# Cross-attention with residual, then a quantised ternary-weight GELU feed-forward block

A Trainium2 kernel in raw Bass, and a series of changes to it. Each change is traced through the code, then its result is given.

The kernel runs five hand-written engine queues; `step(b)` overlaps the attention of batch a = b + 1 with the feed-forward of batch b, over U = 16 units of four groups by four row tiles. Tensor does the projections, scores, transposes and feed-forward products in eight PSUM banks. Scalar does exponentials, GELU and many PSUM evacuations, vector does layer-norm statistics, masking, maxima and quantisation, gpsimd does powers, softmax normalisation and rounding, and sync moves data to and from HBM. The first step has no feed-forward and instead quantises and transposes the two weight matrices piece by piece. Every ordering between queues is a counting semaphore; those listed in `per` are awaited at batch times that value plus an offset, the others at a plain count.

## The inputs

The reference program's inputs, by name, type and shape:

~~~text
x: float32 [8, 512, 512]
ctx_1024: float32 [8, 120, 512]
mask_Bx1xSxS2_ik1: int32 [8, 1, 512, 120]
L0_xattn_wq: float32 [512, 512]
L0_xattn_bq: float32 [512]
L0_xattn_wk: float32 [512, 512]
L0_xattn_bk: float32 [512]
L0_xattn_wv: float32 [512, 512]
L0_xattn_bv: float32 [512]
L0_xattn_wo: float32 [512, 512]
L0_xattn_bo: float32 [512]
L0_ffn_w1: float32 [2048, 512]
L0_ffn_b1: float32 [2048]
L0_ffn_w2: float32 [512, 2048]
L0_ffn_b2: float32 [512]
~~~

## The kernel

This version passes the check below.

~~~python
from contextlib import ExitStack
import concourse.bass as bass
from concourse import mybir
ALU = mybir.AluOpType
ACT = mybir.ActivationFunctionType
F32 = mybir.dt.float32
F32R = mybir.dt.float32r
BF16 = mybir.dt.bfloat16
I32 = mybir.dt.int32
AX_X = mybir.AxisListType.X
P = 128
LN_EPS = 1e-5
RMS_EPS = 1e-5
QUANT_FLOOR = 1e-5
QMAX = 127.0
MASKED_SCORE = 1e-9
MAGIC = 12582912.0
def xattn_bitffn_kernel(nc, x, ctx_in, mask, wq, bq, wk, bk, wv, bv, wo, bo, w1, b1, w2, b2, out):
    NB, S, D = x.shape
    S2 = ctx_in.shape[1]
    F = w1.shape[0]
    HD = 32
    HG = P // HD
    G = D // P
    T = S // P
    KD = D // P
    KF = F // P
    U = G * T
    CH = 512
    FC = F // CH
    GK = HG * S2
    SCALE = float(HD) ** -0.5
    assert S == CH and D == CH and GK <= CH and T == G and FC == 4 and KF == 16
    with ExitStack() as stack:
        def sb(name, shape, dt=F32):
            return stack.enter_context(nc.sbuf_tensor(name, shape, dt))
        def psum(name, shape, dt=F32):
            return stack.enter_context(nc.psum_tensor(name, shape, dt))
        def sem(name):
            return stack.enter_context(nc.semaphore(name))
        ident = sb("ident", [P, P])
        ident_b = sb("ident_b", [P, P], BF16)
        neg_half = sb("neg_half", [P, T])
        masked_c = sb("masked_c", [P, 1])
        bq_col = sb("bq_col", [P, G])
        bk_col = sb("bk_col", [P, G])
        bv_col = sb("bv_col", [P, G])
        bo_row = sb("bo_row", [P, D])
        b1_row = sb("b1_row", [P, F])
        b2_row = sb("b2_row", [P, D])
        wq_h = sb("wq_h", [P, KD, D], F32R)
        wq_l = sb("wq_l", [P, KD, D], F32R)
        wo_h = sb("wo_h", [P, KD, D], F32R)
        wo_l = sb("wo_l", [P, KD, D], F32R)
        wk_s = sb("wk_s", [P, KD, D])
        wv_s = sb("wv_s", [P, KD, D])
        w1T = sb("w1T", [P, KD, F], BF16)
        w2T = sb("w2T", [P, KF, D], BF16)
        w_abs = sb("w_abs", [P, 2, 4])
        w_mean = sb("w_mean", [P, 2])
        w_inv = sb("w_inv", [P, 2])
        w_deq = sb("w_deq", [P, 2])
        hid = sb("hid", [P, 2, F])
        probT = sb("probT", [P, 2, HG, S])
        x2 = sb("x2", [P, T, D])
        xn = sb("xn", [P, T, D])
        xnT_h = sb("xnT_h", [P, KD, S], F32R)
        xnT_l = sb("xnT_l", [P, KD, S], F32R)
        kblk = sb("kblk", [P, G, HG, S2])
        v_s = sb("v_s", [S2, D])
        hidden_key = sb("hidden_key", [P, T, S2], I32)
        qT = sb("qT", [P, G, S])
        ctx_s = qT[0:S2, G - 1]
        prob = sb("prob", [P, 4, GK])
        ctxT = prob[:, 2].rearrange("p (k c) -> p k c", k=KD)
        oT_h = sb("oT_h", [P, G, S], F32R)
        oT_l = sb("oT_l", [P, G, S], F32R)
        nmax = sb("nmax", [P, 4, HG])
        psums = sb("psums", [P, 4, HG])
        pinv = sb("pinv", [P, 4, HG])
        neg_one = sb("neg_one", [P, HG])
        bn1 = sb("bn1", [P, T, 6])
        mv1 = sb("mv1", [P, T, 2])
        veps1 = sb("veps1", [P, T])
        rstd1 = sb("rstd1", [P, T])
        bn2 = sb("bn2", [P, T, 6])
        mv2 = sb("mv2", [P, T, 2])
        ln2 = sb("ln2", [P, 6, T])
        y = sb("y", [P, T, D])
        yq = sb("yq", [P, 4, T])
        y_deq = sb("y_deq", [P, T])
        q_x = sb("q_x", [P, T, D], BF16)
        q_xT = sb("q_xT", [P, KD, P], BF16)
        hs = sb("hs", [P, 7, T])
        h_deq = sb("h_deq", [P, T])
        q_h = sb("q_h", [P, F], BF16)
        q_hT = sb("q_hT", [P, KF, P], BF16)
        ones = q_hT[:, 0:2].rearrange("p k q -> p (k q)").bitcast(F32)
        ps_s = [psum(f"ps_s{i}", [P, CH]) for i in range(3)]
        ps_t = [psum(f"ps_t{i}", [P, CH]) for i in range(2)]
        ps_a = psum("ps_a", [P, CH])
        ps_f = [psum(f"ps_f{i}", [P, CH]) for i in range(2)]
        names = """wq_in wk_in wv_in wo_in piece0_in piece1_in wq_high wq_split wo_high wo_split bias_in bias_col_in x_loaded res_loaded ctx_loaded mask_loaded out0 out1 out2 out3
            consts_pool consts_dve waits_over bias_ready
            w_abs_done w_sum_full w_clipped w_magic wT_full wT_evac w_stats kblk_zero xT_low oT_low
            ln1_part ln1_stats ln1_veps ln1_rstd xn_ready xres_ready hidden_ready
            kv_full ctx_evac k_evac v_evac pt_full pt_evac qo_full qo_evac
            sc_full sc_masked sc_max exp_done inv_ready prob_ready
            wo_full x2_ready ln2_part ln2_stats ln2_math
            y_ready y_abs y_scales y_magic qx_ready x2b2_ready
            f_full f_evac gelu_done sq_done h_abs h_rms h_scales h_magic qh_ready""".split()
        s = {n: sem(n) for n in names}
        per = dict(x_loaded=16, res_loaded=16, ctx_loaded=16, mask_loaded=16, out0=16, out1=16, out2=16, out3=16,
                   ln1_part=T, ln1_stats=T, ln1_veps=1, ln1_rstd=1, xn_ready=T, xres_ready=T, hidden_ready=1,
                   kv_full=3, ctx_evac=1, k_evac=1, v_evac=1, pt_full=KD + U, pt_evac=KD + U, qo_full=2 * G, qo_evac=2 * G, xT_low=KD, oT_low=G,
                   sc_full=U, sc_masked=U, sc_max=U, exp_done=U, inv_ready=U, prob_ready=U,
                   wo_full=T, x2_ready=T, ln2_part=T, ln2_stats=T, ln2_math=7,
                   y_ready=T, y_abs=T, y_scales=6, y_magic=T, qx_ready=T, x2b2_ready=T,
                   f_full=8 * T, f_evac=8 * T, gelu_done=T, sq_done=T, h_abs=T, h_rms=2 * T, h_scales=4 * T,
                   h_magic=T, qh_ready=T)
        credit = dict(f_evac=2, qh_ready=2)
        def wait(eng, name, batch, k):
            v = batch * per[name] + (k + credit.get(name, 0))
            if not isinstance(v, int) or v > 0:
                eng.wait_ge(s[name], v)
        def wait_apart(eng, name, batch, k):
            v = batch * per[name] + (k + credit.get(name, 0))
            if isinstance(v, int):
                eng.wait_ge(s[name], v)
            else:
                eng.wait_ge(s[name], v).then_inc(s["waits_over"], 1)
        LAG = 3
        QO = [("q", 0), ("q", 1), ("q", 2), ("o", 0), ("q", 3), ("o", 1), ("o", 2), ("o", 3)]
        FU = []
        for t in range(T + 1):
            if t < T:
                FU += [("xT", t, 0)] + [("z", t, c) for c in range(FC)]
            if t > 0:
                FU += [("hT", t - 1, 0), ("hT", t - 1, 1), ("y", t - 1, 0)]
        x_v = x.rearrange("b (t p) d -> b p t d", p=P)
        w1_v = w1.rearrange("(j c p) d -> j p c d", p=P, c=KF // 4)
        w2_v = w2.rearrange("(j p) f -> j p f", p=P)
        WP = 4
        mask_v = mask.rearrange("b o (t p) k -> (b o) p t k", p=P)
        out_v = out.rearrange("b (t p) d -> b t p d", p=P)
        block = stack.enter_context(nc.Block())
        @block.sync
        def _(sp):
            sp.dma_start(xn[:], x_v[0]).then_inc(s["x_loaded"], 16)
            sp.dma_start(ctx_s, ctx_in[0]).then_inc(s["ctx_loaded"], 16)
            sp.dma_start(y[:], wq.rearrange("(k p) n -> p k n", p=P)).then_inc(s["wq_in"], 16)
            for v, dst in ((bq, bq_col), (bk, bk_col), (bv, bv_col)):
                sp.dma_start(dst[:], v.rearrange("(g p) -> p g", p=P), allow_slow_non_contiguous=True
                             ).then_inc(s["bias_col_in"], 16)
            for name, w, dst in (("wk_in", wk, wk_s), ("wv_in", wv, wv_s)):
                sp.dma_start(dst[:], w.rearrange("(k p) n -> p k n", p=P)).then_inc(s[name], 16)
            sp.dma_start(hidden_key[:], mask_v[0]).then_inc(s["mask_loaded"], 16)
            def load_piece(n):
                if 2 <= n < 2 * WP + 2:
                    sp.wait_ge(s["w_abs_done"], n - 1)
                elif n >= 2:
                    sp.wait_ge(s["wT_full"], 4 * (n - 2 * WP - 1))
                m, j = divmod(n % (2 * WP), WP)
                if m == 0:
                    dst, src = hid[:, n % 2].rearrange("p (c d) -> p c d", d=D), w1_v[j]
                else:
                    dst, src = hid[:, n % 2], w2_v[j]
                sp.dma_start(dst, src).then_inc(s[f"piece{n % 2}_in"], 16)
            load_piece(0)
            load_piece(1)
            sp.wait_ge(s["wq_split"], 1)
            sp.dma_start(y[:], wo.rearrange("(k p) n -> p k n", p=P)).then_inc(s["wo_in"], 16)
            for v, dst in ((bo, bo_row), (b1, b1_row), (b2, b2_row)):
                sp.dma_start(dst[:], v.rearrange("(a d) -> a d", a=1).to_broadcast([P, v.shape[0]])
                             ).then_inc(s["bias_in"], 16)
            sp.dma_start(x2[:], x_v[0]).then_inc(s["res_loaded"], 16)
            def prefetch(a):
                wait(sp, "pt_full", a, KD)
                sp.dma_start(xn[:], x_v[bass.ds(a + 1, 1)].rearrange("a p t d -> (a p) t d")
                             ).then_inc(s["x_loaded"], 16)
            def prefetch_ctx_and_mask(a):
                wait(sp, "sc_full", a, U)
                sp.dma_start(ctx_s, ctx_in[bass.ds(a + 1, 1)].rearrange("a k d -> (a k) d")
                             ).then_inc(s["ctx_loaded"], 16)
                wait(sp, "sc_masked", a, U)
                sp.dma_start(hidden_key[:], mask_v[bass.ds(a + 1, 1)].rearrange("a p t k -> (a p) t k")
                             ).then_inc(s["mask_loaded"], 16)
            def prefetch_residual(a):
                wait(sp, "x2b2_ready", a, T)
                sp.dma_start(x2[:], x_v[bass.ds(a + 1, 1)].rearrange("a p t d -> (a p) t d")
                             ).then_inc(s["res_loaded"], 16)
            def store(b, tiles):
                for t in tiles:
                    wait(sp, "f_evac", b, FU.index(("y", t, 0)) + 1)
                    sp.dma_start(out_v[bass.ds(b, 1), t].rearrange("a p d -> (a p) d"), y[:, t]
                                 ).then_inc(s[f"out{t}"], 16)
            for n in range(2, 2 * WP):
                load_piece(n)
            prefetch(0)
            for n in range(2 * WP, 4 * WP):
                load_piece(n)
            prefetch_ctx_and_mask(0)
            with sp.Fori(0, NB - 2) as b:
                prefetch_residual(b)
                prefetch(b + 1)
                store(b, range(T - 1))
                prefetch_ctx_and_mask(b + 1)
                store(b, (T - 1,))
            prefetch_residual(NB - 2)
            store(NB - 2, range(T))
            store(NB - 1, range(T))
            for t in range(T):
                wait(sp, f"out{t}", NB - 1, 16)
        @block.tensor
        def _(pe):
            def sum_weights():
                pe.wait_ge(s["w_abs_done"], 2 * WP)
                nc.tensor.matmul(ps_f[0][:, 0:2 * WP], ones, w_abs[:].rearrange("p m j -> p (m j)"),
                                 start=True, stop=True).then_inc(s["w_sum_full"], 1)
            def transpose_piece(n):
                m, j = divmod(n, WP)
                pe.wait_ge(s["w_magic"], n + 1)
                for q in range(4):
                    i = 4 * n + q
                    if i >= 2:
                        pe.wait_ge(s["wT_evac"], i - 1)
                    else:
                        pe.wait_ge(s["w_stats"], 1)
                    for c in range(4):
                        col = c * D + q * P if m == 0 else (4 * q + c) * P
                        last = nc.tensor.transpose(ps_f[i % 2][:, c * P:(c + 1) * P], hid[:, n % 2, col:col + P],
                                                   ident[:])
                    last.then_inc(s["wT_full"], 1)
            def product3(bank, k, kinds, last_k):
                for i, (a, b) in enumerate(kinds):
                    last = nc.tensor.matmul(bank, a, b, start=(k == 0 and i == 0), stop=(last_k and i == 2))
                return last
            def f_bank(b, use):
                n = FU.index(use)
                wait(pe, "f_evac", b, n - 1)
                return ps_f[n % 2]
            def ffn_xT(b, t):
                wait(pe, "qx_ready", b, t + 1)
                bank = f_bank(b, ("xT", t, 0))[:].bitcast(BF16)
                for k in range(KD):
                    last = nc.tensor.transpose(bank[:, k * P:(k + 1) * P], q_x[:, t, k * P:(k + 1) * P], ident_b[:])
                last.then_inc(s["f_full"], 1)
            def ffn_up(b, t):
                wait(pe, "f_evac", b, FU.index(("xT", t, 0)) + 1)
                for c in range(FC):
                    bank = f_bank(b, ("z", t, c))
                    for k in range(KD):
                        last = nc.tensor.matmul(bank[:], q_xT[:, k], w1T[:, k, c * CH:(c + 1) * CH],
                                                start=(k == 0), stop=(k == KD - 1))
                    last.then_inc(s["f_full"], 1)
            def ffn_hT(b, t):
                wait(pe, "qh_ready", b, t + 1)
                for j in range(2):
                    bank = f_bank(b, ("hT", t, j))[:].bitcast(BF16)
                    for i in range(8):
                        f = 8 * j + i
                        last = nc.tensor.transpose(bank[:, i * P:(i + 1) * P], q_h[:, f * P:(f + 1) * P],
                                                   ident_b[:])
                    last.then_inc(s["f_full"], 1)
            def ffn_down(b, t):
                wait(pe, "f_evac", b, FU.index(("hT", t, 1)) + 1)
                bank = f_bank(b, ("y", t, 0))
                for f in range(KF):
                    last = nc.tensor.matmul(bank[:], q_hT[:, f], w2T[:, f], start=(f == 0), stop=(f == KF - 1))
                last.then_inc(s["f_full"], 1)
            def ffn_piece(b, u):
                t, piece = divmod(u, 4)
                if piece == 0:
                    ffn_xT(b, t)
                elif piece == 1:
                    ffn_up(b, t)
                elif t > 0 and piece == 2:
                    ffn_hT(b, t - 1)
                elif t > 0:
                    ffn_down(b, t - 1)
            def a_bank_free(a, n):
                wait(pe, "qo_evac", a, n)
                what, g = QO[n - 1]
                if what == "o":
                    wait(pe, "oT_low", a if n >= 1 else a - 1, g + 1)
            def project_q(a, g):
                n = QO.index(("q", g))
                a_bank_free(a, n)
                if g == 0:
                    wait(pe, "xT_low", a, KD)
                for k in range(KD):
                    wh, wl = wq_h[:, k, g * P:(g + 1) * P], wq_l[:, k, g * P:(g + 1) * P]
                    last = product3(ps_a[:], k, ((wh, xnT_h[:, k]), (wh, xnT_l[:, k]), (wl, xnT_h[:, k])),
                                    k == KD - 1)
                last.then_inc(s["qo_full"], 1)
            def transpose_xn(a, blocks):
                wait(pe, "xn_ready", a, T)
                for k in blocks:
                    wait(pe, "pt_evac", a, k - 1)
                    if k >= 2:
                        wait(pe, "xT_low", a, k - 1)
                    for t in range(T):
                        last = nc.tensor.transpose(ps_t[k % 2][:, t * P:(t + 1) * P], xn[:, t, k * P:(k + 1) * P],
                                                   ident[:])
                    last.then_inc(s["pt_full"], 1)
            def before_units(a, first):
                wait(pe, "ctx_loaded", a, 16)
                wait(pe, "x2_ready", a - 1, 2)
                for k in range(KD):
                    last = nc.tensor.transpose(ps_s[2][:, k * S2:(k + 1) * S2], ctx_s[:, k * P:(k + 1) * P],
                                               ident[0:S2, 0:S2])
                last.then_inc(s["kv_full"], 1)
                if first:
                    pe.wait_ge(s["wq_split"], 1)
                project_q(a, 0)
                wait(pe, "ctx_evac", a, 1)
                wait(pe, "x2_ready", a - 1, T)
                if first:
                    pe.wait_ge(s["wk_in"], 16)
                    pe.wait_ge(s["wv_in"], 16)
                for g in range(G):
                    for k in range(KD):
                        last = nc.tensor.matmul(ps_s[0][:, g * S2:(g + 1) * S2], wk_s[:, k, g * P:(g + 1) * P],
                                                ctxT[:, k], start=(k == 0), stop=(k == KD - 1))
                last.then_inc(s["kv_full"], 1)
                for k in range(KD):
                    last = nc.tensor.matmul(ps_s[1][0:S2, :], ctxT[:, k], wv_s[:, k], start=(k == 0),
                                            stop=(k == KD - 1))
                last.then_inc(s["kv_full"], 1)
            def scores(a, u):
                g, t = divmod(u, T)
                if u == 0:
                    wait(pe, "k_evac", a, 1)
                elif u == 1:
                    wait(pe, "v_evac", a, 1)
                elif u >= 3:
                    wait(pe, "exp_done", a, u - 2)
                if t == 0:
                    wait(pe, "qo_evac", a, QO.index(("q", g)) + 1)
                nc.tensor.matmul(ps_s[u % 3][:, 0:GK], qT[:, g, t * P:(t + 1) * P], kblk[:, g],
                                 start=True, stop=True).then_inc(s["sc_full"], 1)
            def transpose_probs(a, u):
                n = KD + u
                wait(pe, "prob_ready", a, u + 1)
                wait(pe, "pt_evac", a, n - 1)
                if u < 2:
                    wait(pe, "xT_low", a, KD)
                for i in range(HG):
                    last = nc.tensor.transpose(ps_t[n % 2][0:S2, i * P:(i + 1) * P],
                                               prob[:, u % 4, i * S2:(i + 1) * S2], ident[:])
                last.then_inc(s["pt_full"], 1)
            def attend(a, g):
                n = QO.index(("o", g))
                a_bank_free(a, n)
                wait(pe, "pt_evac", a, KD + T * (g + 1))
                for i in range(HG):
                    h = g * HG + i
                    last = nc.tensor.matmul(ps_a[i * HD:(i + 1) * HD, :], v_s[:, h * HD:(h + 1) * HD],
                                            probT[0:S2, g % 2, i], start=True, stop=True)
                last.then_inc(s["qo_full"], 1)
            def project_out(a, tiles, first):
                if tiles[0] == 0:
                    wait(pe, "oT_low", a, G)
                    if first:
                        pe.wait_ge(s["wo_split"], 1)
                for t in tiles:
                    if t < 3:
                        wait(pe, "exp_done", a, U - 2 + t)
                    else:
                        wait(pe, "x2_ready", a, t - 2)
                    for k in range(KD):
                        oh, ol = oT_h[:, k, t * P:(t + 1) * P], oT_l[:, k, t * P:(t + 1) * P]
                        last = product3(ps_s[(t + 1) % 3][:], k, ((oh, wo_h[:, k]), (oh, wo_l[:, k]), (ol, wo_h[:, k])),
                                        k == KD - 1)
                    last.then_inc(s["wo_full"], 1)
            def step(b, attention=True, ffn=True, first=False, more=True):
                a = b + 1
                if attention:
                    before_units(a, first)
                for u in range(U):
                    g, t = divmod(u, T)
                    if attention:
                        scores(a, u)
                    if ffn:
                        ffn_piece(b, u)
                    if first and u == U // 2:
                        sum_weights()
                    if first and u > U // 2:
                        transpose_piece(u - U // 2 - 1)
                    if attention:
                        if t == 0 and g + 1 < G:
                            project_q(a, g + 1)
                        if u >= LAG:
                            transpose_probs(a, u - LAG)
                        if t == 3 and g > 0:
                            attend(a, g - 1)
                if first:
                    transpose_piece(2 * WP - 1)
                if attention:
                    for u in range(U - LAG, U):
                        transpose_probs(a, u)
                    if more:
                        transpose_xn(a + 1, (0, 1))
                    attend(a, G - 1)
                    if more:
                        transpose_xn(a + 1, (2, 3))
                if ffn:
                    ffn_hT(b, T - 1)
                if attention:
                    project_out(a, (0,), first)
                if ffn:
                    ffn_down(b, T - 1)
                if attention:
                    project_out(a, (1, 2, 3), first)
            pe.wait_ge(s["consts_pool"], 2)
            pe.wait_ge(s["consts_dve"], 1)
            transpose_xn(0, range(KD))
            step(-1, ffn=False, first=True)
            with pe.Fori(0, NB - 2) as b:
                step(b)
            step(NB - 2, more=False)
            step(NB - 1, attention=False)
        @block.scalar
        def _(act):
            def evac_pt(a, n):
                wait(act, "pt_full", a, n + 1)
                if n < KD:
                    nc.scalar.copy(xnT_h[:, n], ps_t[n % 2][:]).then_inc(s["pt_evac"], 1)
                else:
                    g, t = divmod(n - KD, T)
                    nc.scalar.copy(probT[0:S2, g % 2, :, t * P:(t + 1) * P],
                                   ps_t[n % 2][0:S2, :].rearrange("p (h q) -> p h q", h=HG)
                                   ).then_inc(s["pt_evac"], 1)
            def evac_qo(a, what, g):
                n = QO.index((what, g))
                wait(act, "qo_full", a, n + 1)
                if what == "q":
                    nc.scalar.activation(qT[:, g], ps_a[:], ACT.Identity, bias=bq_col[:, g:g + 1],
                                         scale=SCALE).then_inc(s["qo_evac"], 1)
                else:
                    nc.scalar.activation(oT_h[:, g], ps_a[:], ACT.Identity, bias=bv_col[:, g:g + 1]
                                         ).then_inc(s["qo_evac"], 1)
            def evac_ctx(a):
                wait(act, "kv_full", a, 1)
                nc.scalar.copy(ctxT, ps_s[2][:, 0:KD * S2].rearrange("p (k c) -> p k c", k=KD)
                               ).then_inc(s["ctx_evac"], 1)
            def evac_v(a):
                wait(act, "kv_full", a, 3)
                nc.scalar.copy(v_s[:], ps_s[1][0:S2, :]).then_inc(s["v_evac"], 1)
            def exps(a, u):
                wait(act, "sc_max", a, u + 1)
                for i in range(HG):
                    last = nc.scalar.activation(prob[:, u % 4, i * S2:(i + 1) * S2],
                                                ps_s[u % 3][:, i * S2:(i + 1) * S2], ACT.Exp,
                                                bias=nmax[:, u % 4, i:i + 1], accum_out=psums[:, u % 4, i:i + 1])
                last.then_inc(s["exp_done"], 1)
            def gelu(b, t):
                wait(act, "f_evac", b, FU.index(("z", t, FC - 1)) + 1)
                nc.scalar.activation(hid[:, t % 2], hid[:, t % 2], ACT.Gelu).then_inc(s["gelu_done"], 1)
            def square_h(b, t):
                wait(act, "gelu_done", b, t + 1)
                if t > 0:
                    wait(act, "f_full", b, FU.index(("hT", t - 1, 1)) + 1)
                nc.scalar.activation(q_h[:], hid[:, t % 2], ACT.Square, accum_out=hs[:, 0, t:t + 1]
                                     ).then_inc(s["sq_done"], 1)
            def sum_abs(n):
                act.wait_ge(s[f"piece{n % 2}_in"], 16 * (n // 2 + 1))
                if n:
                    act.wait_ge(s["w_abs_done"], n)
                m, j = divmod(n, WP)
                nc.scalar.activation(q_h[:], hid[:, n % 2], ACT.Abs, accum_out=w_abs[:, m, j:j + 1]
                                     ).then_inc(s["w_abs_done"], 1)
            def evac_piece(n):
                m, j = divmod(n, WP)
                for q in range(4):
                    i = 4 * n + q
                    act.wait_ge(s["wT_full"], i + 1)
                    if m == 0:
                        dst, src = w1T[:, q, j * CH:(j + 1) * CH], ps_f[i % 2][:]
                    else:
                        dst = w2T[:, 4 * q:4 * q + 4, j * P:(j + 1) * P]
                        src = ps_f[i % 2][:].rearrange("p (c d) -> p c d", c=4)
                    nc.scalar.activation(dst, src, ACT.Copy, bias=-MAGIC).then_inc(s["wT_evac"], 1)
            def step(b, attention=True, ffn=True, more=True, first=False):
                a = b + 1
                if attention:
                    evac_ctx(a)
                    evac_qo(a, "q", 0)
                    evac_v(a)
                for u in range(U):
                    g, t = divmod(u, T)
                    if attention:
                        exps(a, u)
                    if ffn and t == 2:
                        gelu(b, g)
                    if ffn and t == 3:
                        square_h(b, g)
                    if first and u < U // 2:
                        sum_abs(u)
                    if first and u == U // 2:
                        act.wait_ge(s["wo_in"], 16)
                        nc.scalar.copy(wo_h[:], y[:]).then_inc(s["wo_high"], 1)
                    if first and u > U // 2:
                        evac_piece(u - U // 2 - 1)
                    if attention:
                        if t == 0 and g + 1 < G:
                            evac_qo(a, "q", g + 1)
                        if u >= LAG:
                            evac_pt(a, KD + u - LAG)
                        if t == 3 and g > 0:
                            evac_qo(a, "o", g - 1)
                if first:
                    evac_piece(2 * WP - 1)
                if attention:
                    for u in range(U - LAG, U):
                        evac_pt(a, KD + u)
                    if more:
                        evac_pt(a + 1, 0)
                        evac_pt(a + 1, 1)
                    evac_qo(a, "o", G - 1)
                    if more:
                        evac_pt(a + 1, 2)
                        evac_pt(a + 1, 3)
            for k in range(KD):
                evac_pt(0, k)
            act.wait_ge(s["wq_in"], 16)
            nc.scalar.copy(wq_h[:], y[:]).then_inc(s["wq_high"], 1)
            act.wait_ge(s["bias_ready"], 1)
            step(-1, ffn=False, first=True)
            with act.Fori(0, NB - 2) as b:
                step(b)
            step(NB - 2, more=False)
            step(NB - 1, attention=False)
        @block.vector
        def _(dve):
            v = nc.vector
            def weight_scales():
                dve.wait_ge(s["w_sum_full"], 1)
                v.tensor_reduce(out=w_mean[:], in_=ps_f[0][:, 0:2 * WP].rearrange("p (m j) -> p m j", m=2), op=ALU.add,
                                axis=AX_X).then_inc(s["w_stats"], 1)
                dve.wait_ge(s["w_stats"], 1)
                v.tensor_scalar(w_mean[:], w_mean[:], 1.0 / (D * F), QUANT_FLOOR, ALU.mult, ALU.max
                                ).then_inc(s["w_stats"], 1)
                dve.wait_ge(s["w_stats"], 2)
                v.reciprocal(w_inv[:], w_mean[:]).then_inc(s["w_stats"], 1)
                v.tensor_scalar(w_deq[:], w_mean[:], 1.0 / QMAX, None, ALU.mult).then_inc(s["w_stats"], 1)
                dve.wait_ge(s["w_stats"], 4)
            def quantize_piece(n):
                m = n // WP
                dve.wait_ge(s[f"piece{n % 2}_in"], 16 * (WP + n // 2 + 1))
                v.tensor_scalar(hid[:, n % 2], hid[:, n % 2], w_inv[:, m:m + 1], 1.0, ALU.mult, ALU.min
                                ).then_inc(s["w_clipped"], 1)
                dve.wait_ge(s["w_clipped"], n + 1)
                v.tensor_scalar(hid[:, n % 2], hid[:, n % 2], -1.0, MAGIC, ALU.max, ALU.add).then_inc(s["w_magic"], 1)
            def xT_low(a, k):
                wait(dve, "pt_evac", a, k + 1)
                v.tensor_tensor(xnT_l[:, k], ps_t[k % 2][:], xnT_h[:, k].bitcast(F32), ALU.subtract
                                ).then_inc(s["xT_low"], 1)
            def oT_low(a, g):
                n = QO.index(("o", g))
                wait(dve, "qo_evac", a, n + 1)
                v.scalar_tensor_tensor(oT_l[:, g], ps_a[:], bv_col[:, g:g + 1], oT_h[:, g].bitcast(F32),
                                       ALU.add, ALU.subtract).then_inc(s["oT_low"], 1)
            def ln1_stats(a, t):
                if t == 0:
                    wait(dve, "x_loaded", a, 16)
                v.bn_stats(out=bn1[:, t], in_=xn[:, t]).then_inc(s["ln1_part"], 1)
                wait_apart(dve, "ln1_part", a, t + 1)
                v.bn_aggr(out=mv1[:, t], in_=bn1[:, t]).then_inc(s["ln1_stats"], 1)
            def ln1_apply(a, t):
                wait(dve, "ln1_rstd", a, 1)
                v.tensor_scalar(xn[:, t], xn[:, t], mv1[:, t, 0:1], rstd1[:, t:t + 1], ALU.subtract, ALU.mult
                                ).then_inc(s["xn_ready"], 1)
            def hide(a):
                wait(dve, "mask_loaded", a, 16)
                v.tensor_scalar(hidden_key[:], hidden_key[:], 0.0, None, ALU.is_equal).then_inc(s["hidden_ready"], 1)
            def evac_k(a):
                wait(dve, "kv_full", a, 2)
                for i in range(HG):
                    r = slice(i * HD, (i + 1) * HD)
                    last = v.tensor_tensor(kblk[r, :, i], ps_s[0][r, 0:G * S2].rearrange("p (g c) -> p g c", g=G),
                                           bk_col[r].unsqueeze(2).to_broadcast([HD, G, S2]), ALU.add)
                last.then_inc(s["k_evac"], 1)
            def softmax_max(a, u):
                g, t = divmod(u, T)
                sc = ps_s[u % 3][:, 0:GK].rearrange("p (h c) -> p h c", h=HG)
                if u == 0:
                    wait(dve, "hidden_ready", a, 1)
                wait_apart(dve, "sc_full", a, u + 1)
                v.copy_predicated(sc, hidden_key[:, t].unsqueeze(1).to_broadcast([P, HG, S2]),
                                  masked_c[:].unsqueeze(2).to_broadcast([P, HG, S2])).then_inc(s["sc_masked"], 1)
                wait(dve, "sc_masked", a, u + 1)
                v.tensor_reduce(out=nmax[:, u % 4], in_=sc, op=ALU.max, axis=AX_X, negate=True
                                ).then_inc(s["sc_max"], 1)
            def residual(a, t):
                wait(dve, "wo_full", a, t + 1)
                wait(dve, "xres_ready", a, t + 1)
                v.tensor_tensor(x2[:, t], ps_s[(t + 1) % 3][:], x2[:, t], ALU.add).then_inc(s["x2_ready"], 1)
                wait(dve, "x2_ready", a, t + 1)
                v.bn_stats(out=bn2[:, t], in_=x2[:, t]).then_inc(s["ln2_part"], 1)
                wait_apart(dve, "ln2_part", a, t + 1)
                v.bn_aggr(out=mv2[:, t], in_=bn2[:, t]).then_inc(s["ln2_stats"], 1)
                wait(dve, f"out{t}", a - 1, 16)
                wait_apart(dve, "ln2_stats", a, t + 1)
                v.tensor_scalar(y[:, t], x2[:, t], mv2[:, t, 0:1], None, ALU.subtract).then_inc(s["y_ready"], 1)
                wait(dve, "y_ready", a, t + 1)
                v.tensor_reduce(out=yq[:, 0, t:t + 1], in_=y[:, t], op=ALU.max, axis=AX_X,
                                apply_absolute_value=True).then_inc(s["y_abs"], 1)
            def x_scales(b):
                wait(dve, "y_abs", b, T)
                wait(dve, "ln2_math", b, 7)
                v.tensor_tensor(yq[:, 1], yq[:, 0], ln2[:, 5], ALU.mult).then_inc(s["y_scales"], 1)
                wait(dve, "y_scales", b, 1)
                v.tensor_scalar(yq[:, 1], yq[:, 1], QUANT_FLOOR, None, ALU.max).then_inc(s["y_scales"], 1)
                wait(dve, "y_scales", b, 2)
                v.reciprocal(yq[:, 2], yq[:, 1]).then_inc(s["y_scales"], 1)
                v.tensor_scalar(y_deq[:], yq[:, 1], w_deq[:, 0:1], None, ALU.mult).then_inc(s["y_scales"], 1)
                wait(dve, "y_scales", b, 4)
                v.tensor_tensor(yq[:, 3], yq[:, 2], ln2[:, 5], ALU.mult).then_inc(s["y_scales"], 1)
                wait(dve, "y_scales", b, 5)
                v.tensor_scalar(yq[:, 3], yq[:, 3], QMAX, None, ALU.mult).then_inc(s["y_scales"], 1)
            def quantize_x(b, tiles):
                wait(dve, "y_scales", b, 6)
                for t in tiles:
                    v.tensor_scalar(y[:, t], y[:, t], yq[:, 3, t:t + 1], MAGIC, ALU.mult, ALU.add
                                    ).then_inc(s["y_magic"], 1)
            def f_bank(b, use):
                n = FU.index(use)
                wait(dve, "f_full", b, n + 1)
                return ps_f[n % 2]
            def evac_xT(b, t):
                bank = f_bank(b, ("xT", t, 0))[:].bitcast(BF16)
                v.tensor_copy(q_xT[:], bank[:, 0:KD * P].rearrange("p (k q) -> p k q", k=KD)
                              ).then_inc(s["f_evac"], 1)
            def evac_up(b, t):
                wait(dve, "qh_ready", b, t - 1)
                for c in range(FC):
                    bank = f_bank(b, ("z", t, c))
                    v.scalar_tensor_tensor(hid[:, t % 2, c * CH:(c + 1) * CH], bank[:], y_deq[:, t:t + 1],
                                           b1_row[:, c * CH:(c + 1) * CH], ALU.mult, ALU.add
                                           ).then_inc(s["f_evac"], 1)
            def abs_h(b, t):
                wait(dve, "gelu_done", b, t + 1)
                v.tensor_reduce(out=hs[:, 3, t:t + 1], in_=hid[:, t % 2], op=ALU.max, axis=AX_X,
                                apply_absolute_value=True).then_inc(s["h_abs"], 1)
            def quantize_h(b, t):
                wait(dve, "h_abs", b, t + 1)
                wait(dve, "h_rms", b, 2 * t + 2)
                v.tensor_scalar(hs[:, 4, t:t + 1], hs[:, 3, t:t + 1], hs[:, 2, t:t + 1], QUANT_FLOOR, ALU.mult, ALU.max
                                ).then_inc(s["h_scales"], 1)
                wait(dve, "h_scales", b, 4 * t + 1)
                v.reciprocal(hs[:, 5, t:t + 1], hs[:, 4, t:t + 1]).then_inc(s["h_scales"], 1)
                v.tensor_scalar(h_deq[:, t:t + 1], hs[:, 4, t:t + 1], w_deq[:, 1:2], None, ALU.mult
                                ).then_inc(s["h_scales"], 1)
                wait(dve, "h_scales", b, 4 * t + 3)
                v.tensor_scalar(hs[:, 6, t:t + 1], hs[:, 5, t:t + 1], hs[:, 2, t:t + 1], QMAX, ALU.mult, ALU.mult
                                ).then_inc(s["h_scales"], 1)
                wait(dve, "h_scales", b, 4 * t + 4)
                wait(dve, "sq_done", b, t + 1)
                v.tensor_scalar(hid[:, t % 2], hid[:, t % 2], hs[:, 6, t:t + 1], MAGIC, ALU.mult, ALU.add
                                ).then_inc(s["h_magic"], 1)
            def evac_hT(b, t):
                for j in range(2):
                    bank = f_bank(b, ("hT", t, j))[:].bitcast(BF16)
                    v.tensor_copy(q_hT[:, 8 * j:8 * j + 8], bank.rearrange("p (k q) -> p k q", k=8)
                                  ).then_inc(s["f_evac"], 1)
            def evac_down(b, t):
                bank = f_bank(b, ("y", t, 0))
                wait(dve, "x2b2_ready", b, t + 1)
                v.scalar_tensor_tensor(y[:, t], bank[:], h_deq[:, t:t + 1], y[:, t], ALU.mult, ALU.add
                                       ).then_inc(s["f_evac"], 1)
            def ffn_piece(b, u):
                t, piece = divmod(u, 4)
                if piece == 0:
                    evac_xT(b, t)
                    if t > 0:
                        quantize_h(b, t - 1)
                elif piece == 1:
                    evac_up(b, t)
                elif piece == 2 and t > 0:
                    evac_hT(b, t - 1)
                elif piece == 3:
                    abs_h(b, t)
                    if t > 0:
                        evac_down(b, t - 1)
            def step(b, attention=True, ffn=True, next_ln=True, first=False):
                a = b + 1
                if attention:
                    hide(a)
                if ffn:
                    x_scales(b)
                if attention:
                    evac_k(a)
                if ffn:
                    quantize_x(b, (0,))
                for u in range(U):
                    if attention:
                        softmax_max(a, u)
                    if ffn and u == 0:
                        quantize_x(b, range(1, T))
                    if ffn:
                        ffn_piece(b, u)
                    if attention and u % T == 3 and u > T:
                        oT_low(a, u // T - 1)
                    if attention and next_ln and 8 <= u < 12:
                        ln1_stats(a + 1, u - 8)
                    if attention and next_ln and 12 <= u < 16:
                        ln1_apply(a + 1, u - 12)
                    if first and u == U // 2:
                        dve.wait_ge(s["wo_high"], 1)
                        v.tensor_tensor(wo_l[:], y[:], wo_h[:].bitcast(F32), ALU.subtract).then_inc(s["wo_split"], 1)
                        weight_scales()
                    if first and u >= U // 2:
                        quantize_piece(u - U // 2)
                if ffn:
                    quantize_h(b, T - 1)
                if attention:
                    if next_ln:
                        xT_low(a + 1, 0)
                        xT_low(a + 1, 1)
                    oT_low(a, G - 1)
                    if next_ln:
                        xT_low(a + 1, 2)
                        xT_low(a + 1, 3)
                if ffn:
                    evac_hT(b, T - 1)
                if attention:
                    residual(a, 0)
                if ffn:
                    evac_down(b, T - 1)
                if attention:
                    for t in range(1, T):
                        residual(a, t)
            v.memset(ones, 1.0).then_inc(s["consts_dve"], 1)
            v.memset(masked_c[:], MASKED_SCORE).then_inc(s["f_evac"], credit["f_evac"])
            v.memset(kblk[:], 0.0).then_inc(s["kblk_zero"], 1)
            for t in range(T):
                ln1_stats(0, t)
            for t in range(T):
                ln1_apply(0, t)
            for k in range(KD):
                xT_low(0, k)
            dve.wait_ge(s["bias_col_in"], 48)
            v.tensor_scalar(bq_col[:], bq_col[:], SCALE, None, ALU.mult).then_inc(s["bias_ready"], 1)
            dve.wait_ge(s["wq_high"], 1)
            v.tensor_tensor(wq_l[:], y[:], wq_h[:].bitcast(F32), ALU.subtract).then_inc(s["wq_split"], 1)
            dve.wait_ge(s["kblk_zero"], 1)
            step(-1, ffn=False, first=True)
            dve.wait_ge(s["bias_in"], 48)
            with dve.Fori(0, NB - 2) as b:
                step(b)
            step(NB - 2, next_ln=False)
            step(NB - 1, attention=False)
        @block.gpsimd
        def _(pool):
            gp = nc.gpsimd
            def ln1_math(a):
                wait_apart(pool, "ln1_stats", a, T)
                gp.tensor_scalar(veps1[:], mv1[:, :, 1], LN_EPS, 1.0, ALU.add, ALU.mult).then_inc(s["ln1_veps"], 1)
                wait(pool, "ln1_veps", a, 1)
                gp.tensor_tensor(rstd1[:], veps1[:], neg_half[:], ALU.pow).then_inc(s["ln1_rstd"], 1)
            def add_bo(a, t):
                wait(pool, "res_loaded", a, 16)
                gp.tensor_tensor(x2[:, t], x2[:, t], bo_row[:], ALU.add).then_inc(s["xres_ready"], 1)
            def ln2_math(b):
                wait_apart(pool, "ln2_stats", b, T)
                gp.tensor_scalar(ln2[:, 0], mv2[:, :, 1], LN_EPS, 1.0, ALU.add, ALU.mult).then_inc(s["ln2_math"], 1)
                wait(pool, "ln2_math", b, 1)
                gp.tensor_tensor(ln2[:, 1], ln2[:, 0], neg_half[:], ALU.pow).then_inc(s["ln2_math"], 1)
                wait(pool, "ln2_math", b, 2)
                gp.tensor_tensor(ln2[:, 2], mv2[:, :, 1], ln2[:, 1], ALU.mult).then_inc(s["ln2_math"], 1)
                wait(pool, "ln2_math", b, 3)
                gp.tensor_tensor(ln2[:, 3], ln2[:, 2], ln2[:, 1], ALU.mult).then_inc(s["ln2_math"], 1)
                wait_apart(pool, "ln2_math", b, 4)
                gp.tensor_scalar(ln2[:, 3], ln2[:, 3], RMS_EPS, 1.0, ALU.add, ALU.mult).then_inc(s["ln2_math"], 1)
                wait(pool, "ln2_math", b, 5)
                gp.tensor_tensor(ln2[:, 4], ln2[:, 3], neg_half[:], ALU.pow).then_inc(s["ln2_math"], 1)
                wait(pool, "ln2_math", b, 6)
                gp.tensor_tensor(ln2[:, 5], ln2[:, 4], ln2[:, 1], ALU.mult).then_inc(s["ln2_math"], 1)
            def round_x(b, t):
                wait_apart(pool, "y_magic", b, t + 1)
                gp.tensor_scalar(q_x[:, t], y[:, t], 1.0, -MAGIC, ALU.mult, ALU.add).then_inc(s["qx_ready"], 1)
            def add_b2(b, t):
                wait(pool, "qx_ready", b, t + 1)
                gp.tensor_tensor(y[:, t], x2[:, t], b2_row[:], ALU.add).then_inc(s["x2b2_ready"], 1)
            def normalize(a, u):
                wait(pool, "exp_done", a, u + 1)
                gp.tensor_tensor(pinv[:, u % 4], psums[:, u % 4], neg_one[:], ALU.pow).then_inc(s["inv_ready"], 1)
                wait(pool, "inv_ready", a, u + 1)
                pr = prob[:, u % 4].rearrange("p (h c) -> p h c", h=HG)
                gp.tensor_tensor(pr, pr, pinv[:, u % 4].unsqueeze(2).to_broadcast([P, HG, S2]), ALU.mult
                                 ).then_inc(s["prob_ready"], 1)
            def rms_h(b, t):
                wait_apart(pool, "sq_done", b, t + 1)
                gp.tensor_scalar(hs[:, 1, t:t + 1], hs[:, 0, t:t + 1], 1.0 / F, RMS_EPS, ALU.mult, ALU.add
                                 ).then_inc(s["h_rms"], 1)
                wait(pool, "h_rms", b, 2 * t + 1)
                gp.tensor_tensor(hs[:, 2, t:t + 1], hs[:, 1, t:t + 1], neg_half[:, 0:1], ALU.pow
                                 ).then_inc(s["h_rms"], 1)
            def round_h(b, t):
                wait_apart(pool, "h_magic", b, t + 1)
                gp.tensor_scalar(q_h[:], hid[:, t % 2], 1.0, -MAGIC, ALU.mult, ALU.add
                                 ).then_inc(s["qh_ready"], 1)
            def step(b, attention=True, ffn=True, next_ln=True):
                a = b + 1
                if ffn:
                    ln2_math(b)
                    for t in range(T):
                        round_x(b, t)
                for u in range(U):
                    g, t = divmod(u, T)
                    if attention and next_ln and u == 11:
                        ln1_math(a + 1)
                    if attention:
                        normalize(a, u)
                    if ffn and t == 3:
                        rms_h(b, g)
                    if ffn and t == 0 and g > 0:
                        round_h(b, g - 1)
                    if ffn and u < T:
                        add_b2(b, u)
                    if attention and 12 <= u:
                        add_bo(a, u - 12)
                if ffn:
                    round_h(b, T - 1)
            gp.memset(ident[:], 0.0).then_inc(s["consts_pool"], 1)
            pool.wait_ge(s["consts_pool"], 1)
            gp.affine_select(out=ident[:], in_=ident[:], compare_op=ALU.not_equal, fill=1.0, base=0,
                             pattern=[[-1, P]], channel_multiplier=1).then_inc(s["consts_pool"], 1)
            pool.wait_ge(s["consts_pool"], 2)
            gp.tensor_copy(ident_b[:], ident[:]).then_inc(s["consts_pool"], 1)
            gp.memset(neg_half[:], -0.5).then_inc(s["consts_pool"], 1)
            gp.memset(neg_one[:], -1.0).then_inc(s["consts_pool"], 1)
            gp.memset(hs[:, 6], 0.0).then_inc(s["qh_ready"], credit["qh_ready"])
            pool.wait_ge(s["consts_pool"], 5)
            ln1_math(0)
            pool.wait_ge(s["bias_in"], 48)
            step(-1, ffn=False)
            with pool.Fori(0, NB - 2) as b:
                step(b)
            step(NB - 2, next_ln=False)
            step(NB - 1, attention=False)
_INS = ['x', 'ctx_1024', 'mask_Bx1xSxS2_ik1', 'L0_xattn_wq', 'L0_xattn_bq', 'L0_xattn_wk', 'L0_xattn_bk',
        'L0_xattn_wv', 'L0_xattn_bv', 'L0_xattn_wo', 'L0_xattn_bo', 'L0_ffn_w1', 'L0_ffn_b1', 'L0_ffn_w2', 'L0_ffn_b2']
_OUTS = [((8, 512, 512), 'float32')]
def kernel(**inputs):
    import numpy as _np
    import concourse.bacc as _bacc
    from concourse import mybir as _mybir
    from concourse.bass_utils import run_bass_kernel_spmd as _run
    nc = _bacc.Bacc("TRN2", target_bir_lowering=False, num_devices=1, dynamic_dma_scratch_size=1024)
    arrays, args = {}, []
    for name in _INS:
        a = _np.ascontiguousarray(inputs[name])
        arrays[f"in_{name}_dram"] = a
        args.append(nc.dram_tensor(f"in_{name}_dram", a.shape, _mybir.dt.from_np(a.dtype), kind="ExternalInput").ap())
    for i, (shape, dtype) in enumerate(_OUTS):
        dt = _mybir.dt.from_np(_np.dtype(dtype))
        args.append(nc.dram_tensor(f"out_{i}_dram", shape, dt, kind="ExternalOutput").ap())
    xattn_bitffn_kernel(nc, *args)
    r = _run(nc, [arrays], core_ids=[0])
    return r.results[0]["out_0_dram"]
~~~

## The check

Each version is built for the chip and then run in the instruction-level simulator with its race detector on. The run must end, and the outputs must be finite and agree with the reference within bounds. A version can fail by a data race (a PSUM bank conflict among them), a semaphore race, a deadlock, NaN or inf, wrong values, a read of memory that it has not written, or a refusal by the build. The simulator fills memory that was never written with NaN and refuses most reads of bytes that still belong to an earlier tile.

## Change 1, to the kernel above

~~~diff
--- before.py
+++ after.py
@@ -130,6 +130,8 @@
             else:
                 eng.wait_ge(s[name], v).then_inc(s["waits_over"], 1)
         LAG = 3
+        LN1_STATS = (2, 4, 6, 8)
+        LN1_APPLY = (10, 12, 14, 13)
         QO = [("q", 0), ("q", 1), ("q", 2), ("o", 0), ("q", 3), ("o", 1), ("o", 2), ("o", 3)]
         FU = []
         for t in range(T + 1):
@@ -194,15 +196,13 @@
                     wait(sp, "f_evac", b, FU.index(("y", t, 0)) + 1)
                     sp.dma_start(out_v[bass.ds(b, 1), t].rearrange("a p d -> (a p) d"), y[:, t]
                                  ).then_inc(s[f"out{t}"], 16)
-            for n in range(2, 2 * WP):
-                load_piece(n)
             prefetch(0)
-            for n in range(2 * WP, 4 * WP):
+            for n in range(2, 4 * WP):
                 load_piece(n)
             prefetch_ctx_and_mask(0)
             with sp.Fori(0, NB - 2) as b:
+                prefetch(b + 1)
                 prefetch_residual(b)
-                prefetch(b + 1)
                 store(b, range(T - 1))
                 prefetch_ctx_and_mask(b + 1)
                 store(b, (T - 1,))
@@ -381,6 +381,8 @@
                     g, t = divmod(u, T)
                     if attention:
                         scores(a, u)
+                        if u >= LAG:
+                            transpose_probs(a, u - LAG)
                     if ffn:
                         ffn_piece(b, u)
                     if first and u == U // 2:
@@ -390,8 +392,6 @@
                     if attention:
                         if t == 0 and g + 1 < G:
                             project_q(a, g + 1)
-                        if u >= LAG:
-                            transpose_probs(a, u - LAG)
                         if t == 3 and g > 0:
                             attend(a, g - 1)
                 if first:
@@ -493,8 +493,6 @@
                         exps(a, u)
                     if ffn and t == 2:
                         gelu(b, g)
-                    if ffn and t == 3:
-                        square_h(b, g)
                     if first and u < U // 2:
                         sum_abs(u)
                     if first and u == U // 2:
@@ -502,13 +500,15 @@
                         nc.scalar.copy(wo_h[:], y[:]).then_inc(s["wo_high"], 1)
                     if first and u > U // 2:
                         evac_piece(u - U // 2 - 1)
+                    if attention and t == 3 and g > 0:
+                        evac_qo(a, "o", g - 1)
+                    if ffn and t == 3:
+                        square_h(b, g)
                     if attention:
                         if t == 0 and g + 1 < G:
                             evac_qo(a, "q", g + 1)
                         if u >= LAG:
                             evac_pt(a, KD + u - LAG)
-                        if t == 3 and g > 0:
-                            evac_qo(a, "o", g - 1)
                 if first:
                     evac_piece(2 * WP - 1)
                 if attention:
@@ -702,10 +702,10 @@
                         ffn_piece(b, u)
                     if attention and u % T == 3 and u > T:
                         oT_low(a, u // T - 1)
-                    if attention and next_ln and 8 <= u < 12:
-                        ln1_stats(a + 1, u - 8)
-                    if attention and next_ln and 12 <= u < 16:
-                        ln1_apply(a + 1, u - 12)
+                    if attention and next_ln and u in LN1_STATS:
+                        ln1_stats(a + 1, LN1_STATS.index(u))
+                    if attention and next_ln and u in LN1_APPLY:
+                        ln1_apply(a + 1, LN1_APPLY.index(u))
                     if first and u == U // 2:
                         dve.wait_ge(s["wo_high"], 1)
                         v.tensor_tensor(wo_l[:], y[:], wo_h[:].bitcast(F32), ALU.subtract).then_inc(s["wo_split"], 1)
~~~

The change spreads ln1_stats and ln1_apply over other units, moves prefetch earlier, and reorders transpose_probs on the tensor queue and evac_qo and square_h on the scalar queue. Two things are to be checked: whether x_loaded can be reached without vector passing the ln1_stats wait at u == 2, and whether ln1_rstd can be reached without vector passing ln1_apply at u == 10.

Vector's `ln1_stats(a + 1, 0)` at u == 2 waits for `x_loaded` at 16(b + 3). The load that completes this is `prefetch(b + 1)`, now first in the loop body. It waits for `pt_full` at 20(b + 1) + 4, which the `transpose_xn(a + 1, ...)` calls closing tensor's step b - 1 reach, and everything sync awaits before it belongs to step b - 1 or an earlier one. In the first step the wait is 32; `prefetch(0)` needs `pt_full` 4, from the transposes before tensor's step, and stands ahead of `load_piece(2)`. Nothing here needs vector beyond u == 2.

`ln1_apply(a + 1, 0)` at u == 10 waits for `ln1_rstd`, given by `ln1_math` at gpsimd's u == 11, behind `normalize(a, 10)`. That needs `exps(a, 10)`, hence `softmax_max(a, 10)`, which vector issues at the top of unit 10. The four statistics are issued by u == 8. Tiles 3 and 2 are applied at 13 and 14, but `transpose_xn` waits for all T.

`attend` at unit 4g + 3 needs `pt_evac` KD + 4g, last supplied in scalar's unit 4g + 2, so the moved `evac_qo` is fed.

Verdict: it passes the check.

Result: the version passed the check.

## Change 2, on top of change 1

~~~diff
--- before.py
+++ after.py
@@ -381,8 +381,6 @@
                     g, t = divmod(u, T)
                     if attention:
                         scores(a, u)
-                        if u >= LAG:
-                            transpose_probs(a, u - LAG)
                     if ffn:
                         ffn_piece(b, u)
                     if first and u == U // 2:
@@ -394,6 +392,8 @@
                             project_q(a, g + 1)
                         if t == 3 and g > 0:
                             attend(a, g - 1)
+                        if u >= LAG:
+                            transpose_probs(a, u - LAG)
                 if first:
                     transpose_piece(2 * WP - 1)
                 if attention:
@@ -702,10 +702,10 @@
                         ffn_piece(b, u)
                     if attention and u % T == 3 and u > T:
                         oT_low(a, u // T - 1)
-                    if attention and next_ln and u in LN1_STATS:
-                        ln1_stats(a + 1, LN1_STATS.index(u))
-                    if attention and next_ln and u in LN1_APPLY:
-                        ln1_apply(a + 1, LN1_APPLY.index(u))
+                    if attention and next_ln and 8 <= u < 12:
+                        ln1_stats(a + 1, u - 8)
+                    if attention and next_ln and 12 <= u < 16:
+                        ln1_apply(a + 1, u - 12)
                     if first and u == U // 2:
                         dve.wait_ge(s["wo_high"], 1)
                         v.tensor_tensor(wo_l[:], y[:], wo_h[:].bitcast(F32), ALU.subtract).then_inc(s["wo_split"], 1)
@@ -809,12 +809,12 @@
                         round_x(b, t)
                 for u in range(U):
                     g, t = divmod(u, T)
-                    if attention and next_ln and u == 11:
-                        ln1_math(a + 1)
+                    if ffn and t == 0 and g > 0:
+                        rms_h(b, g - 1)
                     if attention:
                         normalize(a, u)
-                    if ffn and t == 3:
-                        rms_h(b, g)
+                    if attention and next_ln and u == LN1_STATS[-1] + 1:
+                        ln1_math(a + 1)
                     if ffn and t == 0 and g > 0:
                         round_h(b, g - 1)
                     if ffn and u < T:
@@ -822,6 +822,7 @@
                     if attention and 12 <= u:
                         add_bo(a, u - 12)
                 if ffn:
+                    rms_h(b, T - 1)
                     round_h(b, T - 1)
             gp.memset(ident[:], 0.0).then_inc(s["consts_pool"], 1)
             pool.wait_ge(s["consts_pool"], 1)
~~~

The change moves transpose_probs after attend, returns ln1_stats and ln1_apply to units 8 to 15, delays rms_h, and places ln1_math after normalize at u == 9. Two things are to be checked: whether vector can finish ln1_stats at u == 11 while gpsimd waits in ln1_math, and whether h_rms reaches quantize_h without gpsimd needing later vector work.

`ln1_math(a + 1)` follows `normalize(a, 9)` and waits for four `ln1_stats`, the fourth issued by vector at u == 11. Meanwhile the batch's `prob_ready` stands at 10. Tensor's units 10 and 11 contain `transpose_probs` of units 7 and 8, needing 8 and 9; a count of 11 is first asked for at unit 13. `evac_hT(b, 1)` rests on `round_h(b, 1)` from gpsimd's unit 8. `oT_low(a, 1)` rests on `attend(a, 1)`, whose `pt_evac` KD + 8 was completed in scalar's unit 10, and on `evac_qo` ahead of `evac_pt` in unit 11. Vector therefore finishes u == 11, and `ln1_rstd` follows before `ln1_apply` at u == 12.

`quantize_h(b, g - 1)` at vector's unit 4g waits for `h_rms` 2g. `rms_h(b, g - 1)` opens gpsimd's unit 4g, behind `normalize(a, 4g - 1)`, which needs `softmax_max(a, 4g - 1)`; its `sq_done` is from scalar's unit 4g - 1. For g = 3 gpsimd must also pass `ln1_math`, which needs vector only through unit 11. The last group runs after both loops, so no later vector work is involved.

Verdict: it passes the check.

Result: the version passed the check.

## Change 3, on top of change 1

~~~diff
--- before.py
+++ after.py
@@ -196,13 +196,15 @@
                     wait(sp, "f_evac", b, FU.index(("y", t, 0)) + 1)
                     sp.dma_start(out_v[bass.ds(b, 1), t].rearrange("a p d -> (a p) d"), y[:, t]
                                  ).then_inc(s[f"out{t}"], 16)
+            for n in range(2, 2 * WP):
+                load_piece(n)
             prefetch(0)
-            for n in range(2, 4 * WP):
+            for n in range(2 * WP, 4 * WP):
                 load_piece(n)
             prefetch_ctx_and_mask(0)
             with sp.Fori(0, NB - 2) as b:
+                prefetch_residual(b)
                 prefetch(b + 1)
-                prefetch_residual(b)
                 store(b, range(T - 1))
                 prefetch_ctx_and_mask(b + 1)
                 store(b, (T - 1,))
@@ -381,8 +383,6 @@
                     g, t = divmod(u, T)
                     if attention:
                         scores(a, u)
-                        if u >= LAG:
-                            transpose_probs(a, u - LAG)
                     if ffn:
                         ffn_piece(b, u)
                     if first and u == U // 2:
@@ -394,6 +394,8 @@
                             project_q(a, g + 1)
                         if t == 3 and g > 0:
                             attend(a, g - 1)
+                        if u >= LAG:
+                            transpose_probs(a, u - LAG)
                 if first:
                     transpose_piece(2 * WP - 1)
                 if attention:
@@ -809,12 +811,12 @@
                         round_x(b, t)
                 for u in range(U):
                     g, t = divmod(u, T)
-                    if attention and next_ln and u == 11:
-                        ln1_math(a + 1)
+                    if ffn and t == 0 and g > 0:
+                        rms_h(b, g - 1)
                     if attention:
                         normalize(a, u)
-                    if ffn and t == 3:
-                        rms_h(b, g)
+                    if attention and next_ln and u == LN1_STATS[-1] + 1:
+                        ln1_math(a + 1)
                     if ffn and t == 0 and g > 0:
                         round_h(b, g - 1)
                     if ffn and u < T:
@@ -822,6 +824,7 @@
                     if attention and 12 <= u:
                         add_bo(a, u - 12)
                 if ffn:
+                    rms_h(b, T - 1)
                     round_h(b, T - 1)
             gp.memset(ident[:], 0.0).then_inc(s["consts_pool"], 1)
             pool.wait_ge(s["consts_pool"], 1)
~~~

The change restores the earlier sync queue order of load_piece, prefetch and prefetch_residual, moves transpose_probs after attend, delays rms_h, and runs ln1_math at u == 9. Two things are to be checked: whether the w_abs_done and x2b2_ready waits ahead of prefetch are met without vector passing ln1_stats at u == 2, and whether h_rms reaches quantize_h without gpsimd needing later vector work.

In the first step vector's `ln1_stats(1, 0)` at u == 2 waits for `x_loaded` 32, and the opening load gives 16. The other 16 come from `prefetch(0)`, which sync now reaches only after `load_piece(2)` to `load_piece(7)`. Each of these waits for `w_abs_done` n - 1, and scalar supplies one per unit, in `sum_abs(u)` behind `exps(0, u)`.

Vector has issued `softmax_max` for units 0 to 2, so `sc_max` is 3 and `exps(0, 3)` waits for 4. `w_abs_done` stays at 3: `load_piece(4)` passes and `load_piece(5)`, needing 4, does not. Vector waits for sync's `prefetch(0)`, sync for `sum_abs(3)`, scalar for `softmax_max(0, 3)`, which is behind vector's wait. The loop holds a second fault: `prefetch_residual(b)` needs `x2b2_ready` T, so `normalize(a, 3)`, behind the same kind of wait. It lies in step 0, after the step that already stops.

`rms_h(b, g - 1)` opens gpsimd's unit 4g and needs vector only through unit 4g - 1, while `quantize_h(b, g - 1)` is in vector's unit 4g. That place holds, and the first step, with `ffn=False`, never calls it.

Verdict: it deadlocks.

Result: the version deadlocked.

~~~text
DeadlockException: Deadlock detected!
simulate(): machine quiescent with 49 timeline(s) still parked — deadlock:
  core 0 I-2348: parked on DeviceAcquire { device: Engine { engine: Activation, component: WAIT_STAGE }, role: OTHER, parts: DeviceParts { mask: 65535, mode: 0 } }
  core 0 I-2348: parked on SemWait { wait: SyncWait { sync_type: semaphore, id: 151, ant_name: Some("sc_max"), wait_mode: sem_ge_imm, wait_value: Some(4), wait_reg: None }, receive_overhead_ns: 8 }
  core 0 I-2349: parked on DeviceAcquire { device: Engine { engine: Activation, component: WAIT_STAGE }, role: OTHER, parts: DeviceParts { mask: 65535, mode: 0 } }
  core 0 I-2350: parked on DeviceAcquire { device: Engine { engine: Activation, component: WAIT_STAGE }, role: OTHER, parts: DeviceParts { mask: 65535, mode: 0 } }
[cut]
~~~
